# A change to a kernel

A Trainium2 kernel in Tile for eight cores. Each change is traced through the code before it is run; then its result is given, and at the end why.

## The inputs

From the reference program:

~~~python
kernel_name = 'mk_recurrent_d1_jaxref_r2_9564ea'
_drawn_inputs = setup_float32
def setup_float32(seed: int=0):
    np.random.seed(seed)
    _w = jnp.asarray
    def _L0_attn_setup():
        import jax, jax.numpy as jnp
        import numpy as np
        D_MODEL = 1024
        N_HEADS = 16
        HEAD_DIM = D_MODEL // N_HEADS
        SCALE = HEAD_DIM ** (-0.5)
        key = jax.random.key(0)
        ks = jax.random.split(key, 9)
        B, L, D = (4, 2048, D_MODEL)
        s = 1.0 / np.sqrt(D)
        inp = {'x': jax.random.normal(ks[0], (B, L, D), dtype=jnp.float32)}
        inp['Wq'] = jax.random.normal(ks[1], (D, D), dtype=jnp.float32) * s
        inp['bq'] = jnp.zeros((D,), dtype=jnp.float32)
        inp['Wk'] = jax.random.normal(ks[2], (D, D), dtype=jnp.float32) * s
        inp['bk'] = jnp.zeros((D,), dtype=jnp.float32)
        inp['Wv'] = jax.random.normal(ks[3], (D, D), dtype=jnp.float32) * s
        inp['bv'] = jnp.zeros((D,), dtype=jnp.float32)
        inp['Wo'] = jax.random.normal(ks[4], (D, D), dtype=jnp.float32) * s
        inp['bo'] = jnp.zeros((D,), dtype=jnp.float32)
        return inp
    _L0_attn_in = _L0_attn_setup()
    def _L0_ffn_setup():
        import jax, jax.numpy as jnp
        import numpy as np
        E = 8
        K = 2
        CAP = 256
        H = 1024
        F = 4096
        key = jax.random.key(0)
        ks = jax.random.split(key, 6)
        inp = {'hidden_states': jax.random.normal(ks[0], (2, 512, H), jnp.float32), 'router_w': jax.random.normal(ks[1], (E, H), jnp.float32) * (0.01 / np.sqrt(H)), 'w1': jax.random.normal(ks[2], (F, H), jnp.float32) * (1.0 / np.sqrt(H)), 'b1': jax.random.normal(ks[3], (F,), jnp.float32) * 0.01, 'w2': jax.random.normal(ks[4], (H, F), jnp.float32) * (1.0 / np.sqrt(F)), 'b2': jax.random.normal(ks[5], (H,), jnp.float32) * 0.01}
        return inp
    _L0_ffn_in = _L0_ffn_setup()
    _d = {'L0_attn_x': _L0_attn_in['x'], 'L0_attn_Wq': _L0_attn_in['Wq'], 'L0_attn_bq': _L0_attn_in['bq'], 'L0_attn_Wk': _L0_attn_in['Wk'], 'L0_attn_bk': _L0_attn_in['bk'], 'L0_attn_Wv': _L0_attn_in['Wv'], 'L0_attn_bv': _L0_attn_in['bv'], 'L0_attn_Wo': _L0_attn_in['Wo'], 'L0_attn_bo': _L0_attn_in['bo'], 'L0_ffn_router_w': _L0_ffn_in['router_w'], 'L0_ffn_w1': _L0_ffn_in['w1'], 'L0_ffn_b1': _L0_ffn_in['b1'], 'L0_ffn_w2': _L0_ffn_in['w2'], 'L0_ffn_b2': _L0_ffn_in['b2']}
    _x0 = _d['L0_attn_x']
    _d['L0_attn_x'] = jax.random.normal(jax.random.fold_in(jax.random.key(0), 1), (4, 1024, 1024), dtype=_x0.dtype)
    del _x0
    return _d
def setup_float32(seed=0):
    import zlib
    import numpy as np
    out = dict(_drawn_inputs(seed))
    spreads = {'L0_attn_bq': (0.0, 0.432),
     'L0_attn_bk': (0.0, 0.333),
     'L0_attn_bv': (0.0, 0.1),
     'L0_attn_bo': (0.0, 2.0)}
    factors = {'L0_ffn_b1': 8.0, 'L0_ffn_b2': 8.0}
    for name, (base, spread) in spreads.items():
        noise = np.random.default_rng([zlib.crc32(name.encode()), seed]).standard_normal(out[name].shape)
        drawn = base * np.exp(spread * noise) if base else spread * noise
        out[name] = jnp.asarray(drawn.astype(out[name].dtype))
    for name, factor in factors.items():
        out[name] = (out[name] * factor).astype(out[name].dtype)
    return out
def setup_inputs():
    return {k: jnp.asarray(v).astype(jnp.bfloat16) for k, v in setup_float32(0).items()}
~~~

## The kernel

This version passes the check below.

~~~python
import contextlib
import concourse.bass as bass
from concourse import mybir
from concourse.masks import make_identity, make_upper_triangular
ACT = mybir.ActivationFunctionType
ALU = mybir.AluOpType
AX = mybir.AxisListType
BF = mybir.dt.bfloat16
F32 = mybir.dt.float32
U32 = mybir.dt.uint32
I32 = mybir.dt.int32
ALL8 = ("core_a", "core_b", "hbm")
LOW4 = ("core_b", "hbm")
GROUPS = [list(range(8))]
NB = 4
D = 1024
CAP = 256.0
NT = 32
NU = 8
NG = 2
H = 512
W = 256
def input_shard_spec():
    return {
        "L0_attn_Wq": (ALL8, None),
        "L0_attn_Wk": (ALL8, None),
        "L0_attn_Wv": (ALL8, None),
        "L0_attn_Wo": (LOW4, None),
        "L0_attn_bq": (ALL8,),
        "L0_attn_bk": (ALL8,),
        "L0_attn_bv": (ALL8,),
        "L0_attn_bo": (LOW4,),
        "L0_ffn_w1": (ALL8, None),
        "L0_ffn_b1": (ALL8,),
        "L0_ffn_w2": (None, ALL8),
        "L0_ffn_b2": (LOW4,),
    }
def kernel(tc, ins, outs):
    nc = tc.nc
    out = outs[0]
    x = ins["L0_attn_x"]
    xrows = x[:, :, :].rearrange("b l d -> (b l) d")
    xquar = x[:, :, :].rearrange("b l (c d) -> (b l c) d", d=W)
    orows = out[:, :, :].rearrange("b l d -> (b l) d")
    pid_s = nc.sync.partition_id()
    kvd = nc.dram_tensor("kvd", [NB * D, 128], BF)
    TT = nc.vector.tensor_tensor
    TS = nc.vector.tensor_scalar
    STT = nc.vector.scalar_tensor_tensor
    COPY = nc.vector.tensor_copy
    MM = nc.tensor.matmul
    def after(inst, dep):
        tc.add_manual_dep(inst.ins, dep.ins.name, mybir.DependencyInfo(
            mybir.DependencyClass.Sync, mybir.DependencyReason.DATA), reason="pace")
        return inst
    with (
        tc.sbuf_pool(name="const", bufs=1) as cp,
        tc.sbuf_pool(name="big", bufs=1) as bp,
        tc.sbuf_pool(name="work", bufs=2) as wp,
        tc.psum_pool(name="ps", bufs=2) as pp,
        contextlib.ExitStack() as early,
        contextlib.ExitStack() as late,
        tc.manual_schedule(engines={mybir.EngineType.PE, mybir.EngineType.DVE,
                                    mybir.EngineType.Activation, mybir.EngineType.Pool}),
    ):
        ep = early.enter_context(tc.sbuf_pool(name="early", bufs=1))
        pid_v = nc.vector.partition_id()
        rwn = ep.tile([8, D], BF, name="rwn")
        nc.scalar.dma_start(out=rwn[:], in_=ins["L0_ffn_router_w"][:, :])
        wnat = {n: ep.tile([128, D], BF, name="n_" + n) for n in ("Wk", "Wv", "Wq")}
        xs = ep.tile([128, NB, D], BF, name="xs")
        for h in range(2):
            nc.sync.dma_start(out=xs[:, 0, h * 512:(h + 1) * 512],
                              in_=x[0, bass.ds(pid_s * 128, 128), h * 512:(h + 1) * 512])
        for b in range(1, NB):
            nc.sync.dma_start(out=xs[:, b, :], in_=x[b, bass.ds(pid_s * 128, 128), :])
        nc.sync.dma_start(out=wnat["Wk"][:], in_=ins["L0_attn_Wk"][:, :])
        nc.sync.dma_start(out=wnat["Wv"][:], in_=ins["L0_attn_Wv"][:, :])
        bias_b = cp.tile([128, 7], BF, name="bias_b")
        for i, n in enumerate(("bq", "bk", "bv")):
            nc.sync.dma_start(out=bias_b[:, i:i + 1], in_=ins["L0_attn_" + n][:].rearrange("(p o) -> p o", o=1))
        nc.sync.dma_start(
            out=bias_b[:, 3:7], in_=ins["L0_ffn_b1"][:].rearrange("(t p) -> p t", p=128),
            allow_slow_non_contiguous=True)
        w1n = ep.tile([128, 4, D], BF, name="w1n")
        w2n = ep.tile([128, 8, 512], BF, name="w2n")
        won = ep.tile([128, 2, D], BF, name="won")
        bob = cp.tile([128, W], BF, name="bob")
        b2b = cp.tile([128, W], BF, name="b2b")
        ident = cp.tile([128, 128], BF, name="ident")
        make_identity(nc, ident[:])
        ones = cp.tile([128, 128], BF, name="ones")
        nc.vector.memset(ones[:], 1.0)
        triu = ep.tile([128, 128], BF, name="triu")
        make_upper_triangular(nc, triu[:])
        trim = ep.tile([128, 128], BF, name="trim")
        nc.gpsimd.tensor_tensor(out=trim[:], in0=triu[:], in1=ones[:], op=ALU.subtract)
        iota = ep.tile([128, 128], BF, name="iota")
        nc.gpsimd.iota(iota[:], [[1, 128]], base=0, channel_multiplier=0, allow_small_or_imprecise_dtypes=True)
        iota8 = cp.tile([128, 8], F32, name="iota8")
        nc.gpsimd.iota(iota8[:], [[1, 8]], base=0, channel_multiplier=0, allow_small_or_imprecise_dtypes=True)
        iotp = cp.tile([128, 1], F32, name="iotp")
        nc.gpsimd.iota(iotp[:], [[0, 1]], base=0, channel_multiplier=1, allow_small_or_imprecise_dtypes=True)
        iott = ep.tile([128, NT], F32, name="iott")
        nc.gpsimd.iota(iott[:], [[1, NT]], base=0, channel_multiplier=0, allow_small_or_imprecise_dtypes=True)
        iotL = ep.tile([128, 4, 16], BF, name="iotL")
        nc.gpsimd.iota(iotL[:], [[0, 4], [1, 16]], base=1, channel_multiplier=0, allow_small_or_imprecise_dtypes=True)
        iotc = cp.tile([128, 4], F32, name="iotc")
        nc.gpsimd.iota(iotc[:], [[1, 4]], base=0, channel_multiplier=0, allow_small_or_imprecise_dtypes=True)
        mhalf = cp.tile([128, 1], F32, name="mhalf")
        nc.vector.memset(mhalf[:], -0.5)
        onesf = cp.tile([128, H], BF, name="onesf")
        nc.vector.memset(onesf[:], 1.0)
        segm = ep.tile([128, 16, NT], BF, name="segm")
        nc.gpsimd.memset(segm[:], 1.0)
        nc.gpsimd.memset(segm[:, :, 0:1], 0.0)
        def blocks(ap, n=8):
            return [ap[:, k * 128:(k + 1) * 128] for k in range(n)]
        def evac(dst, src, eng):
            if eng == "A":
                return nc.scalar.copy(dst, src)
            if eng == "V":
                return COPY(out=dst, in_=src)
            n = dst.shape[1] // 2
            nc.scalar.copy(dst[:, :n], src[:, :n])
            return COPY(out=dst[:, n:], in_=src[:, n:])
        def transposed(srcs):
            ps = pp.tile([128, 8, 128], BF, name="tps", bufs=2)
            for j, s in enumerate(srcs):
                nc.tensor.transpose(ps[:, j, :], s, ident[:])
            return ps
        def transpose8(dst, srcs, eng):
            return evac(dst, transposed(srcs)[:], eng)
        fillers = []
        def fill(n=1):
            for _ in range(min(n, len(fillers))):
                fillers.pop(0)()
        def ln_part(xt, h, st6=None):
            if st6 is None:
                st6 = wp.tile([128, 2, 6], F32, name="st6")
            nc.vector.bn_stats(out=st6[:, h, :], in_=xt[:, h * 512:(h + 1) * 512])
            return st6
        def ln_stats(xt, stat, rstd, st6=None):
            if st6 is None:
                st6 = ln_part(xt, 0)
            ln_part(xt, 1, st6)
            nc.vector.bn_aggr(out=stat, in_=st6[:])
            TS(out=rstd, in0=stat[:, 1:2], scalar1=1e-5, scalar2=None, op0=ALU.add)
        def ln_rstd(rstd):
            nc.gpsimd.tensor_tensor(out=rstd, in0=rstd, in1=mhalf[:], op=ALU.pow)
        def ln_apply(xt, stat, rstd):
            xn = wp.tile([128, D], BF, name="xn")
            TS(out=xn[:], in0=xt, scalar1=stat[:, 0:1], scalar2=rstd, op0=ALU.subtract, op1=ALU.mult)
            return xn
        block = []
        def meet(stream, dsts):
            leave()
            es = contextlib.ExitStack()
            cc = es.enter_context(tc.collective(
                replica_groups=GROUPS, shared_outs=dsts, shared_ins=[], sems=len(dsts), stream=stream))
            block[:] = [es, cc, iter(cc.sems)]
        def leave():
            if block:
                block[0].close()
                block.clear()
        def exchange(dst, src, **kw):
            cc, recv = block[1], next(block[2])
            inc = cc.remote_dma_broadcast_einops(dst, src, remote_sem=recv, **kw)
            return cc.wait_inc(recv, inc, acquire=[dst], acquire_for_writing=[])
        wT = {}
        def make_wT(n, eng):
            wT[n] = cp.tile([128, 8, 128], BF, name="T_" + n)
            return transpose8(wT[n][:], blocks(wnat[n]), eng)
        stat = ep.tile([128, NB, 2], F32, name="stat")
        rstd = ep.tile([128, NB], F32, name="rstd")
        lps = pp.tile([128, NB + 1, 8], F32, name="sm", bufs=1)
        rT = {}
        xnb = {}
        xT = {}
        def raw_T(b, eng):
            rT[b] = ep.tile([128, 8, 128], BF, name="rT", bufs=2)
            transpose8(rT[b][:], blocks(xs[:, b, :]), eng)
        def logits(b):
            for k in range(8):
                MM(lps[:, b, :], lhsT=rT[b][:, k, :], rhs=rwT[:, k, :], start=(k == 0), stop=(k == 7))
        def normalize(b):
            xnb[b] = ln_apply(xs[:, b, :], stat[:, b, :], rstd[:, b:b + 1])
        def xn_T(xn, eng):
            xo = wp.tile([128, 8, 128], BF, name="xo", bufs=4)
            return xo, transpose8(xo[:], blocks(xn), eng)
        def send_x(b, xo):
            if b == 3:
                xT[b] = x_tile("xT3")
                meet("x3", [xT[b][:]])
            exchange(xT[b][:], xo[:], repeat="R p k t -> S p R k t")
        def own_stats(b, st6=None):
            ln_stats(xs[:, b, :], stat[:, b, :], rstd[:, b:b + 1], st6)
        def x_tile(name):
            return bp.tile([128, 8, 8, 128], BF, name=name, tag="xT", bufs=4)
        gT = {}
        xT[0], xT[1], gT[0], xT[2] = [x_tile(n) for n in ("xT0", "xT1", "gT0", "xT2")]
        pall = ep.tile([128, 8, NB, 4], F32, name="pall")
        sla = ep.tile([128, 8, 112], BF, name="sla")
        meet("head", [t[:] for t in (xT[0], pall, xT[1], sla, gT[0], xT[2])])
        own_stats(0)
        ln_rstd(rstd[:, 0:1])
        part = ln_part(xs[:, 1, :], 0)
        rwT = ep.tile([128, 8, 8], BF, name="rwT")
        rps = pp.tile([128, 8, 8], BF, name="tps", bufs=2)
        for k in range(8):
            nc.tensor.transpose(rps[:, k, :], rwn[:, k * 128:(k + 1) * 128], ident[:8, :8])
        nc.scalar.copy(rwT[:], rps[:])
        raw_T(0, "A")
        for k in range(8):
            MM(lps[:, NB, :], lhsT=ones[:], rhs=rwT[:, k, :], start=(k == 0), stop=(k == 7))
        raw_T(1, "A")
        normalize(0)
        own_stats(1, part)
        xo, _ = xn_T(xnb[0], "V")
        send_x(0, xo)
        logits(0)
        ln_rstd(rstd[:, 1:2])
        own_stats(2)
        raw_T(2, "A")
        logits(1)
        ln_rstd(rstd[:, 2:3])
        own_stats(3)
        raw_T(3, "A")
        logits(2)
        ln_rstd(rstd[:, 3:4])
        normalize(1)
        logits(3)
        lraw = ep.tile([128, NB + 1, 8], F32, name="lraw")
        COPY(out=lraw[:], in_=lps[:])
        lg = ep.tile([128, NB, 8], F32, name="lg")
        top = ep.tile([128, NB, 8], F32, name="top")
        idx = ep.tile([128, NB, 8], U32, name="idx")
        pay = ep.tile([128, NB, 4], F32, name="pay")
        ex4 = ep.tile([128, NB, 8], F32, name="ex4")
        se = ep.tile([128, NB], F32, name="se")
        TT(out=lg[:], in0=lraw[:, NB:NB + 1, :].to_broadcast([128, NB, 8]),
           in1=stat[:, :, 0:1].to_broadcast([128, NB, 8]), op=ALU.mult)
        TT(out=lg[:], in0=lraw[:, 0:NB, :], in1=lg[:], op=ALU.subtract)
        TT(out=lg[:], in0=lg[:], in1=rstd[:].unsqueeze(2).to_broadcast([128, NB, 8]), op=ALU.mult)
        for b in range(NB):
            nc.vector.max(out=top[:, b, :], in_=lg[:, b, :])
        TT(out=ex4[:], in0=top[:], in1=top[:, :, 0:1].to_broadcast([128, NB, 8]), op=ALU.subtract)
        nc.scalar.activation(ex4[:], ex4[:], ACT.Exp)
        xo, _ = xn_T(xnb[1], "A")
        make_wT("Wk", "A")
        make_wT("Wv", "A")
        for b in range(NB):
            nc.vector.max_index(out=idx[:, b, :], in_max=top[:, b, :], in_values=lg[:, b, :])
        COPY(out=pay[:, :, 0:2], in_=idx[:, :, 0:2])
        nc.vector.tensor_reduce(out=se[:], in_=ex4[:], axis=AX.X, op=ALU.add)
        nc.vector.reciprocal(out=se[:], in_=se[:])
        TT(out=pay[:, :, 2:4], in0=ex4[:, :, 0:2], in1=se[:].unsqueeze(2).to_broadcast([128, NB, 2]), op=ALU.mult)
        exchange(pall[:], pay[:], repeat="R p b v -> S p R b v")
        def mine(ap):
            return ap.rearrange("p (b r) -> p b r", r=8)[:, :, bass.ds(pid_v, 1)]
        vals = ep.tile([128, NB, 7], BF, name="vals")
        COPY(out=vals[:, :, 0:1], in_=iotp[:].unsqueeze(1).to_broadcast([128, NB, 1]))
        TS(out=vals[:, :, 1:2], in0=mine(iott[:]), scalar1=1.0, scalar2=None, op0=ALU.add)
        COPY(out=vals[:, :, 3:4], in_=stat[:, :, 0:1])
        COPY(out=vals[:, :, 5:6], in_=rstd[:].unsqueeze(2))
        TT(out=vals[:, :, 4:5], in0=stat[:, :, 0:1], in1=vals[:, :, 3:4], op=ALU.subtract)
        TT(out=vals[:, :, 6:7], in0=rstd[:].unsqueeze(2), in1=vals[:, :, 5:6], op=ALU.subtract)
        send_x(1, xo)
        bias = cp.tile([128, 7], F32, name="bias")
        COPY(out=bias[:], in_=bias_b[:])
        carry = cp.tile([128, NB], F32, name="carry")
        phk = {}
        kvs = {}
        def proj(w, xt, half, at=8, between=None):
            ps = pp.tile([128, 512], F32, name="mm", bufs=3)
            for k in range(8):
                if k == at:
                    between()
                MM(ps[:], lhsT=wT[w][:, k, :], rhs=xt[:, half * 4:half * 4 + 4, k, :],
                   start=(k == 0), stop=(k == 7))
            return ps
        def phi_act(ps, col):
            ex = wp.tile([128, 512], BF, name="phe")
            nc.scalar.activation(ex[:], ps[:], ACT.Exp, bias=bias[:, col:col + 1])
            re = wp.tile([128, 512], BF, name="phr")
            act = nc.scalar.activation(re[:], ps[:], ACT.Relu, bias=bias[:, col:col + 1])
            return ex, re, act
        def phi_sum(ex, re, tag="ph"):
            ph = wp.tile([128, 512], BF, name=tag)
            STT(out=ph[:], in0=ex[:], scalar=1.0, in1=re[:], op0=ALU.min, op1=ALU.add)
            return ph
        psk = {}
        def k_proj(b, half, *inner):
            psk[b, half] = phi_act(proj("Wk", xT[b], half, *inner), 1)
            return psk[b, half][2]
        def k_phi(b, half):
            phk[b, half] = phi_sum(*psk[b, half][:2])
        def k_half(b, half):
            k_proj(b, half)
            k_phi(b, half)
        def v_half(b, half):
            v_proj(b, half)
            v_sum(b, half)
        psv = {}
        def v_proj(b, half, *inner):
            psv[b, half] = proj("Wv", xT[b], half, *inner)
        def v_sum(b, half, between=None):
            kv = ep.tile([128, H], F32, name="kv", bufs=2)
            STT(out=kv[:], in0=psv[b, half][:], scalar=bias[:, 2:3], in1=phk[b, half][:], op0=ALU.add, op1=ALU.mult,
                accum_out=carry[:, b:b + 1] if half == 0 else None)
            kvs[b, half] = ep.tile([128, H], BF, name="kvs", bufs=2)
            if between:
                between()
            nc.vector.tensor_tensor_scan(
                out=kvs[b, half][:], data0=onesf[:], data1=kv[:],
                initial=(0.0 if half == 0 else carry[:, b:b + 1]), op0=ALU.mult, op1=ALU.add)
        def kv_store(b, half):
            ps = pp.tile([128, 4, 128], BF, name="kps", bufs=1)
            for j in range(4):
                nc.tensor.transpose(ps[:, j, :], kvs[b, half][:, j * 128:(j + 1) * 128], ident[:])
            kvt = ep.tile([128, 4, 128], BF, name="kvt", bufs=2)
            nc.scalar.copy(kvt[:], ps[:])
            r0 = b * D + half * H
            nc.sync.dma_start(out=kvd[r0:r0 + H, :].rearrange("(j p) c -> p j c", p=128), in_=kvt[:])
        pe = ep.tile([128, 4, NT], F32, name="pe")
        COPY(out=pe[:].rearrange("p v (b r) -> p v b r", r=8), in_=pall[:].rearrange("p r b v -> p v b r"))
        oh = ep.tile([128, 16, NT], BF, name="oh")
        for j in range(2):
            TT(out=oh[:, j * 8:(j + 1) * 8, :], in0=iota8[:].unsqueeze(2).to_broadcast([128, 8, NT]),
               in1=pe[:, j, :].unsqueeze(1).to_broadcast([128, 8, NT]), op=ALU.is_equal)
        run = ep.tile([128, 16, NT], BF, name="run")
        nc.vector.tensor_tensor_scan(
            out=run[:].rearrange("p a t -> p (a t)"), data0=segm[:].rearrange("p a t -> p (a t)"),
            data1=oh[:].rearrange("p a t -> p (a t)"), initial=0.0, op0=ALU.mult, op1=ALU.add)
        pos = pp.tile([128, 16, NT], F32, name="sm", bufs=1)
        def positions():
            MM(pos[:], lhsT=trim[:], rhs=oh[:], start=True, stop=False)
            MM(pos[:], lhsT=ones[:], rhs=run[:], start=False, stop=False)
            MM(pos[:, 8:16, :], lhsT=ones[:], rhs=run[:, 0:8, NT - 1:NT].to_broadcast([128, 8, NT]),
               start=False, stop=True)
        ev1 = k_proj(0, 0, 6, positions)
        for ft in range(4):
            after(nc.sync.dma_start(out=w1n[:, ft, :], in_=ins["L0_ffn_w1"][ft * 128:(ft + 1) * 128, :]), ev1)
        kp = ep.tile([128, 16, NT], BF, name="kp")
        STT(out=kp[:], in0=pos[:], scalar=CAP, in1=oh[:], op0=ALU.is_le, op1=ALU.mult)
        kj = ep.tile([128, 2, NT], F32, name="kj")
        nc.vector.tensor_reduce(
            out=kj[:], in_=kp[:].rearrange("p (j e) t -> p j t e", j=2), axis=AX.X, op=ALU.add)
        kept = ep.tile([128, NT], BF, name="kept")
        TT(out=kept[:], in0=kj[:, 0, :], in1=kj[:, 1, :], op=ALU.max)
        krun = ep.tile([128, NT], BF, name="krun")
        nc.vector.tensor_tensor_scan(
            out=krun[:], data0=onesf[:, :NT], data1=kept[:], initial=0.0, op0=ALU.mult, op1=ALU.add)
        pj = ep.tile([128, 2, NT], F32, name="pj")
        TT(out=pj[:], in0=kj[:], in1=pe[:, 2:4, :], op=ALU.mult)
        TT(out=vals[:, :, 2:3], in0=mine(pj[:, 0, :]), in1=mine(pj[:, 1, :]), op=ALU.add)
        pk = pp.tile([128, 2, NT], F32, name="sm", bufs=1)
        def slots():
            MM(pk[:, 0, :], lhsT=trim[:], rhs=kept[:], start=True, stop=False)
            MM(pk[:, 0, :], lhsT=ones[:], rhs=krun[:], start=False, stop=True)
            MM(pk[:, 1, :], lhsT=ones[:], rhs=kept[:], start=True, stop=True)
        v_proj(0, 0, 6, slots)
        si = ep.tile([128, 3, NT], I32, name="si")
        STT(out=si[:, 0, :], in0=pk[:, 0, :], scalar=127.0, in1=kept[:], op0=ALU.add, op1=ALU.mult)
        TS(out=si[:, 1, :], in0=si[:, 0, :], scalar1=127, scalar2=None, op0=ALU.bitwise_and)
        TS(out=si[:, 2, :], in0=si[:, 0, :], scalar1=7, scalar2=None, op0=ALU.arith_shift_right)
        hif = ep.tile([128, NB, 1], F32, name="hif")
        COPY(out=hif[:], in_=mine(si[:, 1, :]))
        lof = ep.tile([128, NB, 1], F32, name="lof")
        COPY(out=lof[:], in_=mine(si[:, 2, :]))
        ohl = ep.tile([128, NB, 16], BF, name="ohl")
        TT(out=ohl[:], in0=iotL[:], in1=lof[:].to_broadcast([128, NB, 16]), op=ALU.is_equal)
        rhsB = ep.tile([128, NB, 7, 16], BF, name="rhsB")
        TT(out=rhsB[:], in0=ohl[:].unsqueeze(2).to_broadcast([128, NB, 7, 16]),
           in1=vals[:].unsqueeze(3).to_broadcast([128, NB, 7, 16]), op=ALU.mult)
        ohh = ep.tile([128, NB, 128], BF, name="ohh")
        for b in range(NB):
            eng = nc.gpsimd if b < 2 else nc.vector
            eng.tensor_scalar(out=ohh[:, b, :], in0=iota[:], scalar1=hif[:, b, 0:1], scalar2=None, op0=ALU.is_equal)
        fl = ep.tile([128, 2, NT], F32, name="fl")
        STT(out=fl[:, 0, :], in0=pk[:, 1, :], scalar=0.0, in1=iott[:], op0=ALU.is_gt, op1=ALU.mult)
        TS(out=fl[:, 1, :], in0=pk[:, 1, :], scalar1=128.0, scalar2=64.0, op0=ALU.is_ge, op1=ALU.mult)
        k_proj(0, 1)
        pl = pp.tile([128, 112], F32, name="sm", bufs=1)
        for b in range(NB):
            MM(pl[:], lhsT=ohh[:, b, :], rhs=rhsB[:, b, :, :].rearrange("p v s -> p (v s)"), start=(b == 0), stop=(b == NB - 1))
        slo = ep.tile([128, 112], BF, name="slo")
        ev = COPY(out=slo[:], in_=pl[:])
        after(nc.sync.dma_start(out=wnat["Wq"][:], in_=ins["L0_attn_Wq"][:, :]), ev)
        for i in range(4):
            after(nc.sync.dma_start(out=w2n[:, 2 * i:2 * i + 2, :], in_=ins["L0_ffn_w2"][i * 256:(i + 1) * 256, :].rearrange(
                "(t p) f -> p t f", p=128)), ev)
        exchange(sla[:], slo[:], repeat="R p v -> S p R v")
        w1T = cp.tile([128, 4, 8, 128], BF, name="w1T")
        w2T = cp.tile([128, 4, D], BF, name="w2T")
        woT = cp.tile([128, 8, W], BF, name="woT")
        def fill_w1(ft):
            fillers.append(lambda: transpose8(w1T[:, ft, :, :], blocks(w1n[:, ft, :]), "A"))
        def fill_wo(et):
            fillers.append(lambda: transpose8(woT[:, :, et * 128:(et + 1) * 128], blocks(won[:, et, :]), "V"))
        def fill_w2(hh):
            def go():
                ps = transposed([w2n[:, 2 * hh + j, ft * 128:(ft + 1) * 128] for ft in range(4) for j in range(2)])
                COPY(out=w2T[:, :, hh * 256:(hh + 1) * 256], in_=ps[:].rearrange("p (f j) h -> p f (j h)", j=2))
            fillers.append(go)
        fill_w1(0)
        fillers.append(lambda: make_wT("Wq", "A"))
        for ft in range(1, 4):
            fill_w1(ft)
        for hh in range(4):
            fill_w2(hh)
        for et in range(2):
            fill_wo(et)
        k_phi(0, 0)
        v_sum(0, 0)
        v_proj(0, 1)
        k_proj(1, 0)
        fill()
        sl = ep.tile([128, 7, 16], F32, name="sl")
        def merge(a, b):
            nc.vector.tensor_reduce(out=sl[:, a:b, :].rearrange("p v s -> p (v s)"),
                                    in_=sla[:, :, a * 16:b * 16].rearrange("p r v -> p v r"), axis=AX.X, op=ALU.add)
        merge(0, 3)
        tokf = ep.tile([128, 16], F32, name="tokf")
        STT(out=tokf[:], in0=sl[:, 1, :], scalar=128.0, in1=sl[:, 0, :], op0=ALU.mult, op1=ALU.add)
        tokc = ep.tile([128, 16], F32, name="tokc")
        TS(out=tokc[:], in0=tokf[:], scalar1=-128.0, scalar2=0.0, op0=ALU.add, op1=ALU.max)
        own = ep.tile([128, NG, 1], U32, name="own")
        COPY(out=own[:], in_=tokc[:].rearrange("p (g r) -> p g r", g=NG)[:, :, bass.ds(pid_v, 1)])
        xg = [ep.tile([128, D], BF, name=f"xg{g}") for g in range(NG)]
        gat = []
        for g in range(NG):
            gat.append(nc.gpsimd.indirect_dma_start(
                out=xg[g][:], out_offset=None, in_=xrows,
                in_offset=bass.IndirectOffsetOnAxis(ap=own[:, g, :], axis=0)))
        merge(3, 7)
        gst2 = ep.tile([128, 2, 16], F32, name="gst2")
        slv = sl[:, 3:7, :].rearrange("p (k h) s -> p k h s", h=2)
        TT(out=gst2[:], in0=slv[:, :, 0, :], in1=slv[:, :, 1, :], op=ALU.add)
        gst = ep.tile([128, 2, NG, 1], F32, name="gst")
        for k in range(2):
            COPY(out=gst[:, k, :, :], in_=gst2[:, k, :].rearrange("p (g r) -> p g r", g=NG)[:, :, bass.ds(pid_v, 1)])
        v_proj(1, 0)
        kv_store(0, 0)
        k_phi(0, 1)
        xng = {}
        pq = {}
        def q_proj(g):
            pq[g] = [phi_sum(*phi_act(proj("Wq", gT[g], half), 0)[:2], "pq") for half in range(2)]
        def g_apply(g):
            xng[g] = ln_apply(xg[g][:], gst[:, 0, g, :], gst[:, 1, g, :])
        def send_g(g, xo):
            if g == 1:
                gT[g] = x_tile("gT1")
                meet("x", [gT[g][:]])
            exchange(gT[g][:], xo[:], repeat="R p k t -> S p R k t")
        fill()
        g_apply(0)
        xo, ev = xn_T(xng[0], "V")
        send_g(0, xo)
        v_sum(0, 1)
        k_phi(1, 0)
        k_proj(1, 1)
        fill()
        g_apply(1)
        normalize(2)
        v_proj(1, 1)
        kv_store(0, 1)
        xog1, _ = xn_T(xng[1], "V")
        xo2, _ = xn_T(xnb[2], "A")
        send_x(2, xo2)
        send_g(1, xog1)
        fill()
        v_sum(1, 0)
        kv_store(1, 0)
        fill()
        k_phi(1, 1)
        v_sum(1, 1)
        q_proj(0)
        ix4 = ep.tile([128, 16, 4], F32, name="ix4")
        STT(out=ix4[:], in0=tokc[:].unsqueeze(2).to_broadcast([128, 16, 4]), scalar=4.0,
            in1=iotc[:].unsqueeze(1).to_broadcast([128, 16, 4]), op0=ALU.mult, op1=ALU.add)
        own4 = cp.tile([128, NU, 1], U32, name="own4")
        COPY(out=own4[:], in_=ix4[:].rearrange("p (u a) c -> p u (a c)", u=NU)[:, :, bass.ds(pid_v, 1)])
        hp4 = ep.tile([128, 16, 4], F32, name="hp4")
        TS(out=hp4[:], in0=sl[:, 2, :].unsqueeze(2).to_broadcast([128, 16, 4]),
           scalar1=0.5, scalar2=None, op0=ALU.mult)
        hp = cp.tile([128, NU, 1], F32, name="hp")
        COPY(out=hp[:], in_=hp4[:].rearrange("p (u a) c -> p u (a c)", u=NU)[:, :, bass.ds(pid_v, 1)])
        tok = cp.tile([128, 16], U32, name="tok")
        COPY(out=tok[:], in_=tokc[:])
        toks = cp.tile([128, 16], U32, name="toks")
        tk2 = ep.tile([128, 16], F32, name="tk2")
        TS(out=tk2[:], in0=sl[:, 1, :], scalar1=0.5, scalar2=32768.0, op0=ALU.is_lt, op1=ALU.mult)
        STT(out=toks[:], in0=tokf[:], scalar=-128.0, in1=tk2[:], op0=ALU.add, op1=ALU.add)
        TT(out=fl[:, 1, :], in0=fl[:, 1, :], in1=iott[:], op=ALU.add)
        flm = ep.tile([128, 2], F32, name="flm")
        nc.vector.tensor_reduce(out=flm[:, 0:1], in_=fl[:, 0, :], axis=AX.X, op=ALU.max)
        nc.vector.tensor_reduce(out=flm[:, 1:2], in_=fl[:, 1, :], axis=AX.X, op=ALU.min)
        fli = cp.tile([128, 2], I32, name="fli")
        ev = COPY(out=fli[:], in_=flm[:])
        first = nc.sync.value_load(fli[0:1, 1:2], min_val=0, max_val=127)
        copies = iter(range(NT - 1, -1, -1))
        def copy_tiles(n, dep):
            for t in [t for _, t in zip(range(n), copies)]:
                after(nc.sync.dma_start(
                    out=orows[t * 128:(t + 1) * 128, :], in_=xrows[t * 128:(t + 1) * 128, :], cond=(first <= t)), dep)
        kvg, ctr, hT, s2 = {}, {}, {}, {}
        def copy_rest(_):
            copy_tiles(NT, acts[2])
        def gather_kv(g):
            kvg[g] = lp.tile([128, 8, 128], BF, name="kvg", bufs=2)
            for r in range(8):
                nc.gpsimd.indirect_dma_start(
                    out=kvg[g][:, r, :], out_offset=None, in_=kvd[:, :],
                    in_offset=bass.IndirectOffsetOnAxis(ap=tok[:, g * 8 + r:g * 8 + r + 1], axis=0))
        def gather_x(u):
            nc.gpsimd.indirect_dma_start(
                out=xf[:, u, :], out_offset=None, in_=xquar,
                in_offset=bass.IndirectOffsetOnAxis(ap=own4[:, u, :], axis=0))
        def context(g):
            kps = pp.tile([128, 8, 128], BF, name="tps", bufs=2)
            for r in range(8):
                nc.tensor.transpose(kps[:, r, :], kvg[g][:, r, :], ident[:])
            ctx = lp.tile([128, 2, 4, 4, 128], BF, name="ctx")
            for half in range(2):
                for a in range(2):
                    STT(out=ctx[:, a, 0, 2 * half:2 * half + 2, :], in0=kps[:, half * 4 + a:half * 4 + 4:2, :], scalar=0.125,
                        in1=pq[g][half][:].rearrange("p (i a t) -> p a i t", a=2, t=128)[:, a, :, :],
                        op0=ALU.mult, op1=ALU.mult)
            COPY(out=ctx[:, :, 1, :, :], in_=ctx[:, :, 0, :, :])
            COPY(out=ctx[:, :, 2:4, :, :], in_=ctx[:, :, 0:2, :, :])
            exchange(ctr[g][:], ctx[:].rearrange("p a c i t -> p (a c) i t"), rearrange="R p S i t -> S p R i t")
        acts = {}
        def ffn1(q, then={}, n=0, fts=range(4)):
            if q > 1 and 0 in fts:
                hT[q] = hT[q - 2]
            for ft in fts:
                ps = pp.tile([128, 512], F32, name="mm", bufs=3)
                for k in range(8):
                    MM(ps[:], lhsT=w1T[:, ft, k, :], rhs=gT[q // 2][:, (q % 2) * 4:(q % 2) * 4 + 4, k, :],
                       start=(k == 0), stop=(k == 7))
                act = nc.scalar.activation(hT[q][:, ft, :], ps[:], ACT.Gelu, bias=bias[:, 3 + ft:4 + ft])
                acts[q] = act
                copy_tiles(n, act)
                then.get(ft, lambda: None)()
        def ffn2(u, then={}, n=0):
            yt = lp.tile([128, 2, 2, H], BF, name="yt", bufs=2)
            for a in range(2):
                t0 = (u % 2) * 256 + a * 128
                for h in range(2):
                    ps = pp.tile([128, 512], F32, name="mm", bufs=3)
                    for ft in range(4):
                        MM(ps[:], lhsT=hT[u // 2][:, ft, t0:t0 + 128], rhs=w2T[:, ft, h * H:h * H + H],
                           start=(ft == 0), stop=(ft == 3))
                    ev = nc.scalar.copy(yt[:, a, h, :], ps[:])
                    copy_tiles(n if h else 0, ev)
                    then.get(2 * a + h, lambda: None)()
            exchange(yr[u][:], yt[:].rearrange("p a h (c e) -> p (a h c) e", e=W), rearrange="R p S e -> S p R e")
        def out_proj(u):
            sps = pp.tile([128, W], F32, name="sps", bufs=1)
            for r in range(8):
                MM(sps[:], lhsT=ctr[u // 4][:, r, u % 4, :], rhs=woT[:, r, :], start=(r == 0), stop=(r == 7))
            s2[u] = lp.tile([128, W], F32, name="s2", bufs=4)
            TT(out=s2[u][:], in0=sps[:], in1=bob[:], op=ALU.add)
        def finish_sum(u):
            y = yr[u]
            fin[u] = lp.tile([128, W], F32, name="f", bufs=6)
            TT(out=y[:, 0:4, :], in0=y[:, 0:4, :], in1=y[:, 4:8, :], op=ALU.add)
            TT(out=y[:, 0:2, :], in0=y[:, 0:2, :], in1=y[:, 2:4, :], op=ALU.add)
            TT(out=fin[u][:], in0=y[:, 0, :], in1=y[:, 1, :], op=ALU.add)
            TT(out=fin[u][:], in0=fin[u][:], in1=b2b[:], op=ALU.add)
        def sum7():
            fin[7] = pp.tile([128, W], F32, name="fsum", tag="sps", bufs=1)
            MM(fin[7][:], lhsT=ident[:], rhs=b2b[:], start=True, stop=False)
            for r in range(8):
                MM(fin[7][:], lhsT=ident[:], rhs=yr[7][:, r, :], start=False, stop=(r == 7))
        def finish(u):
            f = fin[u]
            th = lp.tile([128, W], F32, name="th", bufs=2)
            nc.scalar.activation(th[:], f[:], ACT.Tanh, scale=hp[:, u, 0:1])
            sf = s2[u]
            STT(out=sf[:], in0=f[:], scalar=hp[:, u, 0:1], in1=sf[:], op0=ALU.mult, op1=ALU.mult)
            STT(out=sf[:], in0=th[:], scalar=1.0, in1=sf[:], op0=ALU.add, op1=ALU.mult)
            res = lp.tile([128, W], BF, name="res", bufs=2)
            TT(out=res[:], in0=sf[:], in1=xf[:, u, :], op=ALU.add)
            og[u] = ogs[u // 4][:, u % 4, :, :]
            exchange(og[u], res[:], repeat="R p e -> S p R e")
        def scatter(u):
            for a in range(2):
                sc = nc.gpsimd.indirect_dma_start(
                    out=orows, out_offset=bass.IndirectOffsetOnAxis(
                        ap=toks[:, u * 2 + a:u * 2 + a + 1], axis=0),
                    in_=og[u][:, 4 * a:4 * a + 4, :].rearrange("p c e -> p (c e)"), in_offset=None,
                    bounds_check=NB * D - 1, oob_is_err=False)
                tc.declare_no_dep(sc.ins, group="scatter", reason="distinct rows")
                tc.add_to_no_dep_group("scatter", sc.ins)
        def pace(fn, n):
            fn()
            copy_tiles(n, acts[0])
        xf = cp.tile([128, NU, W], BF, name="xf")
        hT[0] = cp.tile([128, 4, H], BF, name="hT0")
        hT[1] = cp.tile([128, 4, H], BF, name="hT1")
        for u in range(NU):
            gather_x(u)
        ffn1(0, {0: lambda: kv_store(1, 1), 1: fill, 2: lambda: pace(fill, 1), 3: lambda: pace(fill, 1)})
        after(nc.sync.dma_start(out=won[:], in_=ins["L0_attn_Wo"][:, :].rearrange("(t p) d -> p t d", p=128)), acts[0])
        after(nc.sync.dma_start(out=bob[:], in_=ins["L0_attn_bo"][:].partition_broadcast(128)), acts[0])
        after(nc.sync.dma_start(out=b2b[:], in_=ins["L0_ffn_b2"][:].partition_broadcast(128)), acts[0])
        copy_tiles(1, k_proj(2, 0))
        k_phi(2, 0)
        v_half(2, 0)
        ffn1(1, {0: fill, 1: lambda: fill(2)}, n=2, fts=(0, 1))
        kv_store(2, 0)
        last = nc.values_load(fli[0:1, 0:1], min_val=0, max_val=NT - 1,
                              skip_runtime_bounds_check_because="a tile index from a max over 0..31")
        def kv_half(b, half):
            k_half(b, half)
            v_half(b, half)
            kv_store(b, half)
        leave()
        with tc.If(last >= 20):
            kv_half(2, 1)
            with tc.If(last >= 24):
                normalize(3)
                send_x(3, xn_T(xnb[3], "V")[0])
                leave()
                kv_half(3, 0)
                with tc.If(last >= 28):
                    kv_half(3, 1)
        leave()
        early.close()
        lp = late.enter_context(tc.sbuf_pool(name="late", bufs=1, reuse_waits="tile"))
        yr, fin, og, ogs = {}, {}, {}, {}
        def y_tiles(us):
            for u in us:
                yr[u] = lp.tile([128, 8, W], BF, name="yr", bufs=4)
            return [yr[u][:] for u in us]
        def meet_last(_):
            for g in range(2):
                ogs[g] = bp.tile([128, 4, 8, W], BF, name="ogs", tag="xT", bufs=4)
            y = y_tiles(range(4, 8))
            o = [ogs[u // 4][:, u % 4, :, :] for u in range(8)]
            meet("late", [o[0], o[1], y[0], o[2], o[3], y[1], o[4], o[5], y[2], y[3], o[6], o[7]])
        for g in range(NG):
            ctr[g] = lp.tile([128, 8, 4, 128], BF, name="ctr", bufs=2)
        y = y_tiles(range(4))
        meet("mid", [y[0], y[1], ctr[0][:], y[2], y[3], ctr[1][:]])
        def both(*calls):
            def go():
                for fn, u in calls:
                    fn(u)
            return go
        gather_kv(0)
        ffn1(1, n=1, fts=(2, 3))
        ffn2(0, n=1)
        ffn2(1, n=1)
        gather_kv(1)
        context(0)
        q_proj(1)
        ffn2(2, {1: both((finish_sum, 0)), 3: both((finish_sum, 1))}, n=1)
        ffn2(3, n=1)
        context(1)
        ffn1(2, {0: both((finish_sum, 2)), 1: both((out_proj, 0)),
                 2: both((finish_sum, 3), (meet_last, 0), (out_proj, 1), (finish, 0)),
                 3: both((finish, 1), (copy_rest, 0))}, n=1)
        ffn2(4, {0: both((out_proj, 2)), 2: both((out_proj, 3), (finish, 2), (scatter, 0))})
        ffn2(5, {0: both((finish, 3)), 1: both((scatter, 1)), 3: both((scatter, 2))})
        ffn1(3, {0: both((out_proj, 4)), 1: both((finish_sum, 4), (scatter, 3)),
                 2: both((finish, 4)), 3: both((finish_sum, 5), (out_proj, 5))})
        ffn2(6, {0: both((finish, 5))})
        scatter(4)
        ffn2(7)
        out_proj(6)
        finish_sum(6)
        finish(6)
        out_proj(7)
        scatter(5)
        sum7()
        finish(7)
        scatter(6)
        scatter(7)
        leave()
~~~

## The check

Each version is built for the chip and then run in the instruction-level simulator with its race detector on. The run must end, and the outputs must be finite and agree with the reference within bounds. A version can fail by a data race, a semaphore race, a deadlock, NaN or inf, wrong values, a read of memory that it has not written, or a refusal by the build. The simulator fills memory that was never written with NaN and refuses most reads of bytes that still belong to an earlier tile. Tile gives a tile its slot at its first write; tiles of one tag take their slots in the order in which the code first writes them, while other ready work may be reordered; a deadlock over slots is found when the kernel is built.

## Change 1, to the kernel above

~~~diff
--- before.py
+++ after.py
@@ -286,7 +286,7 @@
             act = nc.scalar.activation(re[:], ps[:], ACT.Relu, bias=bias[:, col:col + 1])
             return ex, re, act
         def phi_sum(ex, re, tag="ph"):
-            ph = wp.tile([128, 512], BF, name=tag)
+            ph = wp.tile([128, 512], BF, name=tag, bufs=4 if tag == "pq" else 2)
             STT(out=ph[:], in0=ex[:], scalar=1.0, in1=re[:], op0=ALU.min, op1=ALU.add)
             return ph
         psk = {}
@@ -571,16 +571,17 @@
             TT(out=fin[u][:], in0=y[:, 0, :], in1=y[:, 1, :], op=ALU.add)
             TT(out=fin[u][:], in0=fin[u][:], in1=b2b[:], op=ALU.add)
         def sum7():
-            fin[7] = pp.tile([128, W], F32, name="fsum", tag="sps", bufs=1)
-            MM(fin[7][:], lhsT=ident[:], rhs=b2b[:], start=True, stop=False)
+            ps = pp.tile([128, 512], F32, name="mm", bufs=3)
+            fin[7] = ps[:, :W]
+            MM(fin[7], lhsT=ident[:], rhs=b2b[:], start=True, stop=False)
             for r in range(8):
-                MM(fin[7][:], lhsT=ident[:], rhs=yr[7][:, r, :], start=False, stop=(r == 7))
+                MM(fin[7], lhsT=ident[:], rhs=yr[7][:, r, :], start=False, stop=(r == 7))
         def finish(u):
-            f = fin[u]
+            f = fin[u][:]
             th = lp.tile([128, W], F32, name="th", bufs=2)
-            nc.scalar.activation(th[:], f[:], ACT.Tanh, scale=hp[:, u, 0:1])
+            nc.scalar.activation(th[:], f, ACT.Tanh, scale=hp[:, u, 0:1])
             sf = s2[u]
-            STT(out=sf[:], in0=f[:], scalar=hp[:, u, 0:1], in1=sf[:], op0=ALU.mult, op1=ALU.mult)
+            STT(out=sf[:], in0=f, scalar=hp[:, u, 0:1], in1=sf[:], op0=ALU.mult, op1=ALU.mult)
             STT(out=sf[:], in0=th[:], scalar=1.0, in1=sf[:], op0=ALU.add, op1=ALU.mult)
             res = lp.tile([128, W], BF, name="res", bufs=2)
             TT(out=res[:], in0=sf[:], in1=xf[:, u, :], op=ALU.add)
@@ -607,10 +608,10 @@
         after(nc.sync.dma_start(out=won[:], in_=ins["L0_attn_Wo"][:, :].rearrange("(t p) d -> p t d", p=128)), acts[0])
         after(nc.sync.dma_start(out=bob[:], in_=ins["L0_attn_bo"][:].partition_broadcast(128)), acts[0])
         after(nc.sync.dma_start(out=b2b[:], in_=ins["L0_ffn_b2"][:].partition_broadcast(128)), acts[0])
-        copy_tiles(1, k_proj(2, 0))
+        copy_tiles(2, k_proj(2, 0))
         k_phi(2, 0)
         v_half(2, 0)
-        ffn1(1, {0: fill, 1: lambda: fill(2)}, n=2, fts=(0, 1))
+        ffn1(1, {0: fill, 1: lambda: fill(2)}, fts=(0, 1))
         kv_store(2, 0)
         last = nc.values_load(fli[0:1, 0:1], min_val=0, max_val=NT - 1,
                               skip_runtime_bounds_check_because="a tile index from a max over 0..31")
@@ -656,8 +657,8 @@
         ffn2(0, n=1)
         ffn2(1, n=1)
         gather_kv(1)
+        q_proj(1)
         context(0)
-        q_proj(1)
         ffn2(2, {1: both((finish_sum, 0)), 3: both((finish_sum, 1))}, n=1)
         ffn2(3, n=1)
         context(1)
~~~

### Trace

1. Hunks in order.
   - `phi_sum`: tag `pq` in pool `work` goes from 2 slots to 4; `ph` stays at 2.
   - `sum7`: the accumulator leaves PSUM tag `sps` for tag `mm` (3 slots); `fin[7]` becomes the view `ps[:, :W]` instead of a tile.
   - `finish`: `f = fin[u][:]`, then `f` is used bare by the Tanh and by the first STT.
   - `copy_tiles(2, k_proj(2, 0))` replaces 1; `ffn1(1, ..., fts=(0, 1))` loses `n=2`, so it issues 0 copies.
   - `q_proj(1)` moves ahead of `context(0)`.

2. Slots of `pq`. `q_proj(0)` builds `pq[0]` from two `phi_sum(..., "pq")` calls, taking slots 0 and 1. `q_proj(1)` takes two more. Does the second pair overwrite what `context(0)` still reads through `in1=pq[g][half][:]`? With 2 slots, the first DVE write of `q_proj(1)` would have to wait for a read standing later on the same DVE queue, which is a cycle. With `bufs=4 if tag == "pq" else 2` it takes slots 2 and 3. There are four `pq` tiles in the program and four slots, so no reuse occurs. That line closes it. The calls without a tag argument give `ph`, whose count stays 2, equal to the pool's default.

3. Space. A `pq` tile is 512 × 2 = 1024 B, so growth is 2048 B per partition. `const` sums to about 41.9 KB: `w1T` 8192, `w2T` 8192, three `T_` tiles 6144, `woT` 4096, `xf` 4096, two `hT` 8192, the rest about 3 KB. `big` is 4 × 16384 = 65536. `work` is now 128 + 4096 + 8192 + 3 × 2048 + 4096 = 22656. `early` is about 67200 and `late` about 66560, and they are not open together. The peak is about 197300 B, against the roughly 208 KiB (212992 B) that the Trainium skill gives as usable in its SBUF page. About 15 KB remain.

4. Inputs of the moved `q_proj(1)`. It reads `wT["Wq"]`, written by a filler, and `gT[1]`, received by `exchange(gT[g][:], ...)` in `send_g(1, xog1)`. Is the filler drained by then? The second filler is `make_wT("Wq", "A")`; `q_proj(0)` already reads it much earlier. Is `gT[1]` live? Its tag `xT` has 4 slots. The sequence is xT0, xT1, gT0, xT2, gT1, perhaps xT3, then `ogs`. The `ogs` tiles arrive in `meet_last`, inside `ffn1(2)`, which follows the new place and itself still reads `gT[1]`. The earlier read only shortens a life.

5. Queue order after the move. PE: `ffn2(1)` matmuls, 16 matmuls of `q_proj(1)`, then eight transposes of `kvg[0]`. ACT: Exp and Relu twice. DVE: two `pq` STTs, then the context STTs. Can the projection wait for something produced by `context(0)`? Its `mm` tiles need earlier `mm` tiles evacuated by `nc.scalar.copy(yt...)`, already ahead on ACT. `yt` has 2 slots: `ffn2(0)` and `ffn2(1)` take both, with no wait. `phe`/`phr` slots are freed by DVE STTs ahead in order; the second pair of `q_proj(1)` takes the other slot. No dependency points forward, so there is no cycle.

6. Exchange order in stream `mid`. The semaphores are taken by `next(block[2])` against y0, y1, ctr0, y2, y3, ctr1. Calls: `ffn2(0)`, `ffn2(1)`, `context(0)`, `ffn2(2)`, `ffn2(3)`, `context(1)`. `q_proj` calls no `exchange`, so each destination still meets its own semaphore.

7. PSUM for `sum7`. Banks: `tps` 2, `sm` 1, `mm` 3, `kps` 1, `sps` 1, in all 8. The old `fsum` shared `sps`, so the total stays 8. The new tile is [128, 512] F32 = 2048 B, one bank. Its first matmul has `start=True`, which clears the bits of the whole bank per the Trainium skill's PSUM page. Does another group have that bank open? `ffn2(7)` takes four `mm` tiles, each finished with `stop=True` and evacuated by ACT; `sum7` is the fifth in that run and takes the slot of the second of those four, whose copy into `yt` precedes. No `mm` tile follows. Columns 256 to 511 are never read, since `fin[7]` covers only `:W`.

8. Could `sum7` deadlock? It needs `yr[7]`, filled by the exchange at the end of `ffn2(7)`, ahead of it. Formerly it also waited for the `s2[7]` add to free `sps`; now `out_proj(7)` holds `sps` alone and its TT frees it. The wait set is smaller.

9. Operands of `finish`. For u < 7, `fin[u][:]` is the full SBUF tile, as before. For u = 7 it is a full slice of a two-dimensional view, [128, 256]. The kernel already slices views, for instance `xt[:, h * 512:(h + 1) * 512]` in `ln_part`. The Tanh reads PSUM on ScalarE and the STT reads PSUM on VectorE with `in1=sf` in SBUF: one PSUM tensor input only. Do the two reads collide in one bank? Both go through the same tracked tile, and Tile serializes two engines on one PSUM bank. The tile also stays live until both accessors end, even though only a view is kept; `transposed(srcs)[:]` keeps a view in the same way.

10. Copies. `zip(range(n), copies)` tests `range` first, so with n = 0 or after n items no tile index is swallowed. Counts: `pace` 2 (31, 30), then 2 (29, 28), `ffn1(1)` first half 0, second half 2, `ffn2(0)` to `ffn2(3)` 8, `ffn1(2)` 4, that is 18 (indices 31 to 14). `copy_rest` issues the remaining 14, indices 13 to 0. Formerly it was 21 and 11. All 32 tiles are issued once.

11. Could a late copy overwrite a scattered row? `copy_rest` runs at ft 3 of `ffn1(2)`; the first `scatter` is in `ffn2(4)`, later in the code. Both write `orows`, and the no-dependency group `"scatter"` holds only the scatters, so copy-to-scatter edges remain. `acts[2]` is set before `then` runs at ft 0. The doubled copy waits on the Relu returned by `k_proj(2, 0)`, which waits for no copy. `first` is loaded before any copy.

12. Weighing. The riskiest access is `context(0)` reading `pq[0]` after `q_proj(1)` has written its pair; the four-slot line closes it. Second is `fin[7]` as a view into an `mm` bank, closed by the evacuations ahead of it and by single-bank tracking. No fault was followed to a failure, so the forecast is that the version passes.

Verdict before the run: it passes the check (chance of passing: 90 in 100).

### Result

The version passed the check.

## Why change 1 passed

A near version deadlocked:

~~~text
concourse.bass_interp.DeadlockException: Deadlock detected!
Tile pq_1266 (needed by I-1267, InstTensorScalarPtr from kernel.py::290) is waiting for a slot of tag 'pq' (without tag= or offset=, a tile's tag is its name) of pool 'work' (bufs=2); all of that tag's slots are held by pq_729, pq_744.
If the tiles on a line above must be live at the same time, raise bufs= for their tag or give some of them another tag.
Core 0, ins I-1282, InstTensorScalarPtr from kernel.py::290 deadlocked waiting for instruction I-1267, InstTensorScalarPtr from kernel.py::290 to start in instruction I-1282
[cut]
~~~

From that version to this one:

~~~diff
--- before.py
+++ after.py
@@ -287,5 +287,5 @@
             return ex, re, act
         def phi_sum(ex, re, tag="ph"):
-            ph = wp.tile([128, 512], BF, name=tag)
+            ph = wp.tile([128, 512], BF, name=tag, bufs=4 if tag == "pq" else 2)
             STT(out=ph[:], in0=ex[:], scalar=1.0, in1=re[:], op0=ALU.min, op1=ALU.add)
             return ph
~~~

The change could most easily have broken at `q_proj(1)`, now ahead of `context(0)`. `context(0)` still reads `pq[0]` through `in1=pq[g][half][:]`, so both tiles of `q_proj(0)` are live while `q_proj(1)` writes two more. The manually ordered DVE stream puts those new writes before the reads that would free the old slots. Four `pq` tiles exist in the whole program, and `bufs=4 if tag == "pq" else 2` gives each its own slot, so no write waits for a later instruction.

The near version differs only by that argument. There the pool default of 2 applied. Its message says `pq_1266`, needed by I-1267, waits for a slot of tag `pq` while `pq_729` and `pq_744` hold both. Likely these two are the halves from `q_proj(0)` and `pq_1266` is the first half of `q_proj(1)`. I-1282, from the same source line, waits behind I-1267 and is likely the second half. The reads that would release a slot stand later on DVE.

The unchanged kernel lived with two slots because `context(0)` stood before `q_proj(1)`. The deciding rule comes from the message and the Tile rules: a tile needs a free slot at its first write, and a slot is held until its readers are done.

The trace in hindsight. The forecast was right. Step 2 decided it: it counted four `pq` tiles against four slots and named the cycle that two slots would give, which the near run then showed. One remark in step 4 is false without effect: the earlier read does not shorten the life of `gT[1]`, because `ffn1(2)` and `ffn1(3)` still read that tile after it. Its life is unchanged, so the slots of tag `xT` are not affected. The space sum, the bank count of 8 and the copy counts of 18 and 14 recount correctly. The pass settles the doubts of steps 3 to 11 only for the build and simulator. How the new code behaves on a chip is not run. Step 9's reliance on Tile tracking a kept view rested partly on another use of a view; the pass supports it here.

To carry over. When a producer is moved ahead of the last reader of the previous tiles of its tag on a fixed-order engine, count the tiles live together at its first write and compare that with `bufs`, including the pool default.
